# A change to a kernel

A Trainium2 kernel in Tile for eight cores. Each change is traced through the code before it is run; then its result is given, and at the end why.

## The inputs

From the reference program:

~~~python
kernel_name = 'mk_recurrent_d1_jaxref_r8_dbb3de'
_drawn_inputs = setup_float32
def setup_float32(seed: int=0):
    np.random.seed(seed)
    _w = jnp.asarray
    def _L0_attn_setup():
        import jax, jax.numpy as jnp
        import numpy as np
        D_MODEL, NUM_HEADS, D_HEAD, SEQ, BATCH = (128, 16, 64, 512, 1)
        key = jax.random.key(0)
        ks = jax.random.split(key, 5)
        scale = 1.0 / np.sqrt(D_MODEL)
        x = jax.random.normal(ks[0], (BATCH, SEQ, D_MODEL), dtype=jnp.float32)
        W_K = jax.random.normal(ks[1], (NUM_HEADS, D_HEAD, D_MODEL), dtype=jnp.float32) * scale
        W_Q = jax.random.normal(ks[2], (NUM_HEADS, D_HEAD, D_MODEL), dtype=jnp.float32) * scale
        W_V = jax.random.normal(ks[3], (NUM_HEADS, D_HEAD, D_MODEL), dtype=jnp.float32) * scale
        W_O = jax.random.normal(ks[4], (D_MODEL, NUM_HEADS * D_HEAD), dtype=jnp.float32) * scale
        return {'x': x, 'W_K': W_K, 'W_Q': W_Q, 'W_V': W_V, 'W_O': W_O}
    _L0_attn_in = _L0_attn_setup()
    def _L0_ffn_setup():
        import jax, jax.numpy as jnp
        import numpy as np
        HIDDEN = 128
        INTER = 512
        key = jax.random.key(0)
        k1, k2, k3, k4, k5 = jax.random.split(key, 5)
        hidden_states = jax.random.normal(k1, (4, 256, HIDDEN), dtype=jnp.float32)
        W1 = jax.random.normal(k2, (HIDDEN, INTER), dtype=jnp.float32) * (1.0 / np.sqrt(HIDDEN))
        b1 = jax.random.normal(k3, (INTER,), dtype=jnp.float32) * 0.02
        W2 = jax.random.normal(k4, (INTER, HIDDEN), dtype=jnp.float32) * (1.0 / np.sqrt(INTER))
        b2 = jax.random.normal(k5, (HIDDEN,), dtype=jnp.float32) * 0.02
        return {'hidden_states': hidden_states, 'W1': W1, 'b1': b1, 'W2': W2, 'b2': b2}
    _L0_ffn_in = _L0_ffn_setup()
    _d = {'L0_attn_x': _L0_attn_in['x'], 'L0_attn_W_K': _L0_attn_in['W_K'], 'L0_attn_W_Q': _L0_attn_in['W_Q'], 'L0_attn_W_V': _L0_attn_in['W_V'], 'L0_attn_W_O': _L0_attn_in['W_O'], 'L0_ffn_W1': _L0_ffn_in['W1'], 'L0_ffn_b1': _L0_ffn_in['b1'], 'L0_ffn_W2': _L0_ffn_in['W2'], 'L0_ffn_b2': _L0_ffn_in['b2']}
    _x0 = _d['L0_attn_x']
    _d['L0_attn_x'] = jax.random.normal(jax.random.fold_in(jax.random.key(0), 1), (4, 1024, 128), dtype=_x0.dtype)
    del _x0
    return _d
def setup_float32(seed=0):
    import zlib
    import numpy as np
    out = dict(_drawn_inputs(seed))
    spreads = {}
    factors = {'L0_ffn_b1': 8.0, 'L0_ffn_b2': 8.0}
    for name, (base, spread) in spreads.items():
        noise = np.random.default_rng([zlib.crc32(name.encode()), seed]).standard_normal(out[name].shape)
        drawn = base * np.exp(spread * noise) if base else spread * noise
        out[name] = jnp.asarray(drawn.astype(out[name].dtype))
    for name, factor in factors.items():
        out[name] = (out[name] * factor).astype(out[name].dtype)
    return out
def setup_inputs():
    return {k: jnp.asarray(v).astype(jnp.bfloat16) for k, v in setup_float32(0).items()}
~~~

## The kernel

This version passes the check below.

~~~python
import contextlib
import concourse.bass as bass
from concourse import mybir
from concourse.masks import make_identity
BF = mybir.dt.bfloat16
F32 = mybir.dt.float32
ACTF = mybir.ActivationFunctionType
ALU = mybir.AluOpType
ET = mybir.EngineType
def input_shard_spec():
    return {
        "L0_attn_x": (("core_a", "core_b"), None, None),
        "L0_attn_W_K": ("hbm", None, None),
        "L0_attn_W_Q": ("hbm", None, None),
        "L0_attn_W_V": ("hbm", None, None),
        "L0_attn_W_O": (None, "hbm"),
    }
def kernel(tc, ins, outs):
    nc = tc.nc
    x, out = ins["L0_attn_x"], outs[0]
    psum = bass.MemoryType.PSUM
    with (
        contextlib.ExitStack() as ctx,
        tc.tile_pool(name="const", bufs=1) as cp,
        tc.tile_pool(name="work", bufs=2) as wp,
        tc.tile_pool(name="pt", bufs=14) as ptp,
        tc.tile_pool(name="ps_s", bufs=2, space=psum) as ps_s,
        tc.tile_pool(name="ps_z", bufs=2, space=psum) as ps_z,
        tc.tile_pool(name="ps_m", bufs=2, space=psum) as ps_m,
        tc.manual_schedule(engines={ET.PE, ET.Activation, ET.DVE, ET.Pool}),
    ):
        every = [cp.tile([128, 8, 258 if jj == 3 else 256], BF, name=f"every{jj}") for jj in range(4)]
        geve = cp.tile([128, 8, 512], BF, name="geve")
        pid = nc.gpsimd.partition_id()
        cc = ctx.enter_context(
            tc.collective(replica_groups=[list(range(8))], shared_outs=[e[:] for e in every] + [geve[:]], sems=5)
        )
        xs = cp.tile([128, 4, 2, 128], BF, name="xs")
        xv = x[0].rearrange("(j p t) d -> p j t d", p=128, t=2)
        wq = cp.tile([128, 4, 128], BF, name="wq")
        wk = cp.tile([128, 4, 128], BF, name="wk")
        wv = cp.tile([128, 4, 128], BF, name="wv")
        wo = cp.tile([128, 4, 128], BF, name="wo")
        w1 = cp.tile([128, 4, 128], BF, name="w1")
        w2 = cp.tile([128, 4, 128], BF, name="w2")
        b1 = cp.tile([128, 4], BF, name="b1")
        b2 = cp.tile([128, 128], BF, name="b2")
        def wview(name):
            return ins[name][:, :, :].rearrange("n h d -> (n h) d").rearrange("(c p) d -> p c d", p=128)
        wkv, wqv, wvv = wview("L0_attn_W_K"), wview("L0_attn_W_Q"), wview("L0_attn_W_V")
        nc.sync.dma_start(out=xs[:, 0], in_=xv[:, 0])
        nc.sync.dma_start(out=xs[:, 1], in_=xv[:, 1])
        nc.sync.dma_start(out=wk[:, 0], in_=wkv[:, 0])
        nc.sync.dma_start(out=wq[:, 0], in_=wqv[:, 0])
        nc.sync.dma_start(out=xs[:, 2], in_=xv[:, 2])
        nc.sync.dma_start(out=wv[:, 0], in_=wvv[:, 0])
        nc.sync.dma_start(out=xs[:, 3], in_=xv[:, 3])
        for w, v in ((wk, wkv), (wq, wqv), (wv, wvv)):
            nc.sync.dma_start(out=w[:, 1:4], in_=v[:, 1:4])
        nc.sync.dma_start(out=w1[:], in_=ins["L0_ffn_W1"][:, :].rearrange("h (c i) -> h c i", c=4))
        with nc.allow_non_contiguous_dma("small bias loads"):
            nc.sync.dma_start(out=b1[:], in_=ins["L0_ffn_b1"][:].rearrange("(c i) -> i c", c=4))
            nc.sync.dma_start(out=b2[:], in_=ins["L0_ffn_b2"][:].partition_broadcast(128))
        nc.sync.dma_start(out=w2[:], in_=ins["L0_ffn_W2"][:, :].rearrange("(c i) h -> i c h", c=4))
        nc.sync.dma_start(out=wo[:], in_=ins["L0_attn_W_O"][:, :].rearrange("d (c f) -> d c f", c=4))
        eps = cp.tile([128, 1], F32, name="eps")
        nc.vector.memset(eps[:], 1e-5)
        wz = cp.tile([128, 512], BF, name="wz")
        nc.vector.memset(wz[:], 0.0)
        ident = cp.tile([128, 128], BF, name="ident")
        make_identity(nc, ident[:])
        va = cp.tile([128, 8, 8, 65], BF, name="va")
        nc.gpsimd.memset(va[:, :, :, 64:65], 1.0)
        mv = cp.tile([128, 4, 2, 2], F32, name="mv")
        vpe = cp.tile([128, 4, 2], F32, name="vpe")
        cst = cp.tile([128, 3, 4, 2], F32, name="cst")
        nc.gpsimd.memset(cst[:, 0], 1e-5)
        nc.gpsimd.memset(cst[:, 1], -0.5)
        nc.gpsimd.memset(cst[:, 2], -1.0)
        rstd = cp.tile([128, 4, 2], F32, name="rstd")
        xn = cp.tile([128, 4, 2, 128], BF, name="xn")
        xh = cp.tile([128, 4, 2, 128], F32, name="xh")
        def ln_bn(j):
            sts = []
            for t in range(2):
                st = wp.tile([128, 6], F32, name="st", bufs=8)
                nc.vector.bn_stats(out=st[:], in_=xs[:, j, t])
                sts.append(st)
            return sts
        def ln_aggr(j, sts):
            for t in range(2):
                nc.vector.bn_aggr(out=mv[:, j, t], in_=sts[t][:])
        def ln_stat(j):
            ln_aggr(j, ln_bn(j))
        def ln_rstd(a, b):
            nc.gpsimd.tensor_tensor(out=vpe[:, a:b], in0=mv[:, a:b, :, 1], in1=cst[:, 0, a:b], op=ALU.add)
            nc.gpsimd.tensor_tensor(out=rstd[:, a:b], in0=vpe[:, a:b], in1=cst[:, 1, a:b], op=ALU.pow)
        def ln_sqrt(j):
            nc.scalar.activation(vpe[:, j : j + 1], mv[:, j : j + 1, :, 1], ACTF.Sqrt, bias=eps[:])
        def ln_recip(j):
            nc.vector.reciprocal(rstd[:, j : j + 1], vpe[:, j : j + 1])
        nb = cp.tile([128, 4, 2], F32, name="nb")
        def ln_norm_act(j):
            nc.gpsimd.tensor_tensor(out=nb[:, j], in0=mv[:, j, :, 0], in1=rstd[:, j], op=ALU.mult)
            nc.gpsimd.tensor_tensor(out=nb[:, j], in0=nb[:, j], in1=cst[:, 2, j], op=ALU.mult)
            for t in range(2):
                nc.scalar.activation(
                    xn[:, j, t], xs[:, j, t], ACTF.Identity, bias=nb[:, j, t : t + 1], scale=rstd[:, j, t : t + 1]
                )
        def ln_norm(j, eng):
            for t in range(2):
                eng.tensor_scalar(
                    out=xn[:, j, t], in0=xs[:, j, t], scalar1=mv[:, j, t, 0:1], scalar2=rstd[:, j, t : t + 1],
                    op0=ALU.subtract, op1=ALU.mult,
                )
        wkT = cp.tile([128, 4, 128], BF, name="wkT")
        wqT = cp.tile([128, 4, 128], BF, name="wqT")
        wvT = cp.tile([128, 4, 128], BF, name="wvT")
        woT = cp.tile([128, 4, 128], BF, name="woT")
        late = []
        def flush():
            while late:
                late.pop(0)()
        def evict(engine, dst, src):
            if engine == "act":
                nc.scalar.copy(dst, src)
            else:
                nc.vector.tensor_copy(dst, src)
                flush()
        def wtrans(jobs):
            n = sum(b - a for _, _, a, b, _, _ in jobs)
            p = ps_m.tile([128, n, 128], BF, name="wtp", tag="m")
            o = 0
            for src, dst, a, b, scale, engine in jobs:
                for c in range(a, b):
                    nc.tensor.transpose(p[:, o + c - a], src[:, c], ident[:])
                o += b - a
            o = 0
            for src, dst, a, b, scale, engine in jobs:
                if engine == "act":
                    nc.scalar.activation(dst[:, a:b], p[:, o : o + b - a], ACTF.Copy, scale=scale)
                else:
                    nc.vector.tensor_scalar(
                        out=dst[:, a:b], in0=p[:, o : o + b - a], scalar1=scale, scalar2=None, op0=ALU.mult
                    )
                o += b - a
        xnT = cp.tile([128, 1024], BF, name="xnT")
        kq = cp.tile([128, 4, 2, 1024], BF, name="kq")
        def xtrans(jj):
            p = ps_m.tile([128, 2, 128], BF, name="xtp", tag="m")
            for t in range(2):
                nc.tensor.transpose(p[:, t], xn[:, jj, t], ident[:])
            nc.vector.tensor_copy(
                xnT[:, jj * 256 : jj * 256 + 256].rearrange("d (p t) -> d t p", t=2), p[:]
            )
        def kqp(c, jj, e1="dve", e2="dve"):
            p = ps_m.tile([128, 2, 256], F32, name="kqp", tag="m")
            cols = slice(jj * 256, jj * 256 + 256)
            for k, w in enumerate((wkT, wqT)):
                nc.tensor.matmul(p[:, k], w[:, c], xnT[:, cols], start=(k == 0), stop=(k == 1), skip_group_check=True)
            if e1 == e2:
                evict(e1, kq[:, c, :, cols], p[:])
            else:
                evict(e1, kq[:, c, 0, cols], p[:, 0])
                evict(e2, kq[:, c, 1, cols], p[:, 1])
        def v0(jj, engine):
            p = ps_m.tile([128, 2, 128], F32, name="v0p", tag="m")
            for t in range(2):
                kt = 2 * jj + t
                nc.tensor.matmul(
                    p[:, t], xnT[:, kt * 128 : kt * 128 + 128], wvT[:, 0],
                    start=(t == 0), stop=(t == 1), skip_group_check=True,
                )
            evict(engine, va[:, 2 * jj : 2 * jj + 2, 0:2, 0:64], p[:].rearrange("p t (h e) -> p t h e", h=2))
        def vproj(c, half, engine="dve"):
            p = ps_m.tile([128, 4, 128], F32, name="vp", tag="m")
            for i in range(4):
                kt = 4 * half + i
                nc.tensor.matmul(
                    p[:, i], xnT[:, kt * 128 : kt * 128 + 128], wvT[:, c],
                    start=(i == 0), stop=(i == 3), skip_group_check=True,
                )
            evict(
                engine, va[:, 4 * half : 4 * half + 4, 2 * c : 2 * c + 2, 0:64],
                p[:].rearrange("p k (h e) -> p k h e", h=2),
            )
        avg = cp.tile([128, 128], BF, name="avg")
        nc.gpsimd.memset(avg[:], 1.0 / 128.0)
        xnh = cp.tile([128, 512], BF, name="xnh")
        hT = cp.tile([128, 4, 512], BF, name="hT")
        gm = cp.tile([128, 512], BF, name="gm")
        g = cp.tile([128, 2, 512], BF, name="g")
        def ffn_x():
            nc.gpsimd.tensor_copy(out=xnh[:], in_=xnT[:, bass.ds((pid % 2) * 512, 512)])
        def ffn_h(k):
            p = ps_m.tile([128, 512], F32, name="hp", tag="m")
            nc.tensor.matmul(p[:], w1[:, k], xnh[:], start=True, stop=True)
            nc.vector.tensor_scalar(
                out=hT[:, k], in0=p[:], scalar1=b1[:, k : k + 1], scalar2=0.0, op0=ALU.add, op1=ALU.max
            )
            flush()
        def ffn_y(jl):
            p = ps_m.tile([128, 2, 128], F32, name="yp", tag="m")
            nc.tensor.matmul(
                p[:], avg[:], b2[:].unsqueeze(1).to_broadcast([128, 2, 128]), start=True, stop=False, skip_group_check=True
            )
            for t in range(2):
                for k in range(4):
                    hv = hT[:, k, jl * 256 : jl * 256 + 256].rearrange("i (p t) -> i t p", t=2)
                    nc.tensor.matmul(
                        p[:, t], hv[:, t], w2[:, k], start=False, stop=(t == 1 and k == 3), skip_group_check=True
                    )
            th = wp.tile([128, 2, 128], F32, name="th")
            nc.scalar.activation(th[:], p[:], ACTF.Tanh, scale=0.5)
            nc.vector.scalar_tensor_tensor(
                out=gm[:, jl * 256 : jl * 256 + 256].rearrange("p (t d) -> p t d", t=2), in0=th[:], scalar=1.0,
                in1=p[:], op0=ALU.add, op1=ALU.mult,
            )
            flush()
        def g_send():
            inc = cc.remote_dma_broadcast_einops(geve[:], gm[:], remote_sem=cc.sems[4], repeat="R p f -> S p R f")
            cc.wait_inc(cc.sems[4], inc, acquire=[geve[:]])
        def g_take():
            nc.gpsimd.tensor_copy(out=g[:], in_=geve[:, bass.ds((pid // 2) * 2, 2), :])
        units = []
        for c in range(3):
            for jj in range(4):
                units.append((jj, c, [2 * jj, 2 * jj + 1], True))
                for k in range(0, 2 * jj, 2):
                    units.append((jj, c, [k, k + 1], False))
        D = lambda jj: (jj, 3, [2 * jj, 2 * jj + 1], True)
        O = lambda jj, k: (jj, 3, [k, k + 1], False)
        units += [D(2), D(1), D(0), O(2, 0), O(2, 2), O(1, 0), D(3), O(3, 0), O(3, 2), O(3, 4)]
        n = len(units)
        avseq = []
        for c in range(4):
            for jj in range(4) if c < 3 else (0, 2, 1, 3):
                grp = [u for u in range(n) if units[u][0] == jj and units[u][1] == c]
                if c < 3:
                    grp = grp[1:] + grp[:1]
                elif jj == 3:
                    grp = grp[1:3] + grp[:1] + grp[3:]
                for i, u in enumerate(grp):
                    avseq.append((u, i == 0, i == len(grp) - 1))
        pts = {}
        def scores(u):
            jj, c, kts, diag = units[u]
            p = ps_s.tile([128, 2, 512], F32, name="sp", tag="s")
            for i, kt in enumerate(kts):
                q0 = 128 if (diag and i == 1) else 0
                w = 256 - q0
                for hh in range(2):
                    rows = slice(hh * 64, hh * 64 + 64)
                    nc.tensor.matmul(
                        p[:, hh, i * 256 : i * 256 + w],
                        kq[rows, c, 0, kt * 128 : kt * 128 + 128],
                        kq[rows, c, 1, jj * 256 + q0 : jj * 256 + 256],
                        start=(i == 0), stop=(i == 1), skip_group_check=True,
                    )
            pt = ptp.tile([128, 2, 512], BF, name="pt")
            w = 384 if diag else 512
            nc.scalar.activation(pt[:, :, 0:w], p[:, :, 0:w], ACTF.Exp, scale=0.125)
            pts[u] = pt
            if u > 3:
                mask(u)
        def mask(u):
            pt = pts[u]
            if units[u][3]:
                v = pt[:].rearrange("p h (s q) -> p h s q", s=2)[:, :, :, 0:128]
                nc.gpsimd.affine_select(
                    out=v, in_=v, pattern=[[0, 2], [0, 2], [1, 128]], compare_op=ALU.is_ge, fill=0.0,
                    base=0, channel_multiplier=-1,
                )
        cur = {}
        rden = cp.tile([128, 4, 4, 2, 2], F32, name="rden")
        zsb = {}
        ztb = {}
        minet = [cp.tile([128, 258 if jj == 3 else 256], BF, name=f"mine{jj}") for jj in range(4)]
        ok = cp.tile([128, 64], F32, name="ok")
        def certify():
            r = rden[:].rearrange("p c j t h -> p (c j t h)")
            nc.vector.tensor_scalar(out=ok[:], in0=r, scalar1=1e-30, scalar2=None, op0=ALU.is_ge)
            nc.vector.scalar_tensor_tensor(out=ok[:], in0=r, scalar=1e30, in1=ok[:], op0=ALU.is_le, op1=ALU.mult)
            nc.vector.tensor_reduce(out=minet[3][:, 256:257], in_=ok[:], op=ALU.min, axis=mybir.AxisListType.X)
            nc.vector.tensor_copy(minet[3][:, 257:258], minet[3][:, 256:257])
        def av(u, first, last):
            jj, c, kts, diag = units[u]
            if first:
                cur["z"] = ps_z.tile([128, 2, 2, 65], F32, name="zp", tag="z")
            z = cur["z"]
            pt = pts.pop(u)
            st = first
            for i, kt in enumerate(kts):
                for hh in range(2):
                    for t in range(2):
                        if diag and i == 1:
                            if t == 0:
                                continue
                            lhs = pt[:, hh, 256:384]
                        else:
                            lhs = pt[:, hh, i * 256 + t * 128 : i * 256 + t * 128 + 128]
                        nc.tensor.matmul(
                            z[:, t, hh], lhs, va[:, kt, 2 * c + hh], start=st, stop=last and i == 1,
                            skip_group_check=True,
                        )
                        st = False
            if last:
                if c not in zsb:
                    zsb[c] = wp.tile([128, 4, 2, 2, 64], BF, name="zs")
                r = rden[:, c, jj]
                nc.vector.reciprocal(r, z[:, :, :, 64])
                if c == 3 and jj == 3:
                    certify()
                late.append(
                    lambda: nc.vector.tensor_tensor(
                        out=zsb[c][:, jj], in0=z[:, :, :, 0:64],
                        in1=r.unsqueeze(3).to_broadcast([128, 2, 2, 64]), op=ALU.mult,
                    )
                )
        def ztrans(c, a, b):
            flush()
            if c not in ztb:
                ztb[c] = cp.tile([128, 4, 256], BF, name=f"zt{c}")
            p = ps_m.tile([128, b - a, 2, 128], BF, name="ztp", tag="m")
            for jj in range(a, b):
                for t in range(2):
                    nc.tensor.transpose(p[:, jj - a, t], zsb[c][:, jj, t].rearrange("p h e -> p (h e)"), ident[:])
            nc.vector.tensor_copy(ztb[c][:, a:b], p[:].rearrange("p j t q -> p j (t q)"))
        sems = list(cc.sems)
        ops = {}
        def outproj_a(jj):
            p = ps_m.tile([128, 2, 128], F32, name="op", tag="m")
            ops[jj] = p
            for c in range(3):
                for t in range(2):
                    zv = ztb[c][:, jj].rearrange("f (p t) -> f t p", t=2)
                    nc.tensor.matmul(
                        p[:, t], zv[:, t], woT[:, c], start=(c == 0 and t == 0), stop=False, skip_group_check=True
                    )
        def outproj_b(jj, send=True):
            p = ops.pop(jj)
            for t in range(2):
                zv = ztb[3][:, jj].rearrange("f (p t) -> f t p", t=2)
                nc.tensor.matmul(p[:, t], zv[:, t], woT[:, 3], start=False, stop=(t == 1), skip_group_check=True)
            sg = wp.tile([128, 2, 128], F32, name="sg")
            nc.vector.tensor_tensor(
                out=sg[:], in0=p[:],
                in1=g[:, jj // 2, (jj % 2) * 256 : (jj % 2) * 256 + 256].rearrange("p (t d) -> p t d", t=2), op=ALU.mult,
            )
            mine = minet[jj]
            nc.vector.tensor_tensor(
                out=mine[:, 0:256].rearrange("p (t d) -> p t d", t=2), in0=sg[:], in1=xh[:, jj], op=ALU.add
            )
            if not send:
                return
            inc = cc.remote_dma_broadcast_einops(every[jj][:], mine[:], remote_sem=sems[jj], repeat="R p f -> S p R f")
            cc.wait_inc(sems[jj], inc, acquire=[every[jj][:]])
        def finish(jj):
            ob = wp.tile([128, 4, 256], BF, name="ob", bufs=4)
            ev = every[jj][:, :, 0:256].rearrange("p (b h) f -> p b h f", h=2)
            ov = out[:, jj * 256 : jj * 256 + 256, :].rearrange("b (p t) d -> p b (t d)", t=2)
            for h in ((slice(0, 2), slice(2, 4)) if jj == 3 else (slice(0, 4),)):
                nc.vector.tensor_tensor(out=ob[:, h], in0=ev[:, h, 0], in1=ev[:, h, 1], op=ALU.add)
                nc.sync.dma_start(out=ov[:, h], in_=ob[:, h])
        warm = ps_z.tile([128, 512], F32, name="warm", tag="z")
        def dummy(k):
            for _ in range(k):
                nc.tensor.matmul(warm[:], wz[:, 0:128], wz[:], start=True, stop=True)
        dummy(7)
        ln_stat(0)
        ln_sqrt(0)
        st1 = ln_bn(1)
        ln_recip(0)
        ln_aggr(1, st1)
        ln_sqrt(1)
        ln_norm(0, nc.vector)
        ln_recip(1)
        wtrans([(wk, wkT, 0, 1, 1.0, "act"), (wq, wqT, 0, 1, 1.0, "act")])
        nc.scalar.preload_act_table_set("exp_and_others")
        xtrans(0)
        ln_norm(1, nc.vector)
        dummy(1)
        kqp(0, 0)
        xtrans(1)
        wtrans([(wv, wvT, 0, 1, 1.0, "act")])
        st2 = ln_bn(2)
        scores(0)
        wtrans([(wk, wkT, 1, 4, 1.0, "act")])
        kqp(0, 1)
        ln_aggr(2, st2)
        ln_rstd(2, 3)
        ln_stat(3)
        v0(0, "dve")
        ln_norm(2, nc.vector)
        scores(1)
        ln_rstd(3, 4)
        scores(2)
        dummy(1)
        xtrans(2)
        ln_norm(3, nc.vector)
        kqp(0, 2)
        wtrans([(wq, wqT, 1, 4, 1.0, "act")])
        xtrans(3)
        scores(3)
        v0(1, "dve")
        kqp(0, 3)
        scores(4)
        kqp(1, 0)
        for u in (0, 1, 2, 3):
            mask(u)
        ffn_x()
        nc.gpsimd.tensor_scalar(out=xh[:], in0=xs[:], scalar1=0.5, scalar2=0.0, op0=ALU.mult, op1=ALU.add)
        zq = []
        state = {"a": 0, "s": 5}
        F = [
            lambda: v0(2, "dve"), lambda: kqp(1, 1),
            lambda: wtrans([(wv, wvT, 1, 4, 1.0, "act"), (wo, woT, 0, 4, 0.5, "act")]),
            lambda: v0(3, "dve"), lambda: kqp(1, 2), lambda: vproj(1, 0),
            lambda: kqp(1, 3), lambda: vproj(1, 1),
            lambda: ffn_h(0), lambda: kqp(2, 0), lambda: ffn_h(1), lambda: kqp(2, 1), lambda: ffn_h(2),
            lambda: kqp(2, 2), lambda: ffn_h(3), lambda: kqp(2, 3), lambda: vproj(2, 0), lambda: vproj(2, 1),
            lambda: ffn_y(0), lambda: kqp(3, 0), lambda: ffn_y(1), lambda: kqp(3, 1), lambda: (kqp(3, 2), g_send()),
            lambda: kqp(3, 3), lambda: vproj(3, 0), lambda: (vproj(3, 1), g_take()),
        ]
        NF = [2, 3, 2, 2] + [2] * 9
        def pop():
            if F and state["f"] > 0:
                state["f"] -= 1
                F.pop(0)()
        while state["s"] < 31:
            lim = state["s"] - 2
            state["f"] = NF.pop(0) if NF else 0
            q, zq[:] = list(zq), []
            pop()
            k = 0
            while state["a"] < n and avseq[state["a"]][0] < lim and k < 2:
                u, first, last = avseq[state["a"]]
                av(u, first, last)
                state["a"] += 1
                k += 1
                if last:
                    zq.append(units[u][:2])
                if k == 1:
                    pop()
                    for jj, c in q:
                        if jj == 3:
                            ztrans(c, 0, 4)
                    q = []
            while F and state["f"] > 0:
                pop()
            flush()
            for _ in range(2):
                scores(state["s"])
                state["s"] += 1
        while F:
            pop() if state["f"] > 0 else F.pop(0)()
        todo = []
        fin = []
        def outb(jj):
            outproj_b(jj)
            fin.append(jj)
            if len(fin) > 2:
                finish(fin.pop(0))
        def step():
            if todo:
                todo.pop(0)()
        while state["a"] < n:
            s = state["s"]
            if s < n:
                scores(s)
                state["s"] += 1
            step()
            lim = s - 1 if s < n else n
            while state["a"] < n and avseq[state["a"]][0] < lim:
                u, first, last = avseq[state["a"]]
                av(u, first, last)
                state["a"] += 1
                if last:
                    flush()
                    jj, c = units[u][:2]
                    if c < 3:
                        if jj == 3:
                            todo.append(lambda c=c: ztrans(c, 0, 4))
                    else:
                        todo.append(lambda jj=jj: (ztrans(3, jj, jj + 1), outproj_a(jj)))
                        todo.append(lambda jj=jj: outb(jj))
            if len(todo) > 3:
                step()
        while todo:
            step()
        for jj in fin:
            finish(jj)
        ones = cp.tile([128, 1], BF, name="ones")
        nc.vector.memset(ones[:], 1.0)
        fp = ps_m.tile([1, 8], F32, name="fp", tag="m")
        nc.tensor.matmul(fp[:], ones[:], every[3][:, :, 256], start=True, stop=True)
        fsum = cp.tile([1, 1], F32, name="fsum")
        nc.vector.tensor_reduce(out=fsum[:], in_=fp[:], op=ALU.add, axis=mybir.AxisListType.X)
        bad = cp.tile([1, 1], mybir.dt.int32, name="bad")
        nc.vector.tensor_scalar(out=bad[:], in0=fsum[:], scalar1=1023.5, scalar2=None, op0=ALU.is_lt)
        badv = nc.values_load(bad[0:1, 0:1], min_val=0, max_val=1)
        ctx.close()
        with tc.If(badv < 1):
            for c in range(4):
                zf = cp.tile([128, 8, 2, 64], BF, name=f"zf{c}")
                for hh in range(2):
                    rows = slice(hh * 64, hh * 64 + 64)
                    for qt in range(8):
                        nk = qt * 128 + 128
                        p = ps_s.tile([128, 1024], F32, name="fs", tag="s")
                        for k0 in range(0, nk, 512):
                            k1 = min(nk, k0 + 512)
                            nc.tensor.matmul(
                                p[:, k0:k1], kq[rows, c, 1, qt * 128 : qt * 128 + 128], kq[rows, c, 0, k0:k1],
                                start=True, stop=True,
                            )
                        sc = wp.tile([128, 1024], F32, name="fsc")
                        nc.vector.tensor_copy(sc[:, 0:nk], p[:, 0:nk])
                        if nk < 1024:
                            nc.vector.memset(sc[:, nk:1024], -1e10)
                        nc.gpsimd.affine_select(
                            out=sc[:, nk - 128 : nk], in_=sc[:, nk - 128 : nk], pattern=[[-1, 128]],
                            compare_op=ALU.is_ge, fill=-1e10, base=0, channel_multiplier=1,
                        )
                        mx = wp.tile([128, 1], F32, name="fmx")
                        nc.vector.tensor_reduce(out=mx[:], in_=sc[:], op=ALU.max, axis=mybir.AxisListType.X)
                        nc.vector.tensor_scalar(out=mx[:], in0=mx[:], scalar1=-0.125, scalar2=None, op0=ALU.mult)
                        pr = wp.tile([128, 1024], BF, name="fpr")
                        den = wp.tile([128, 1], F32, name="fden")
                        nc.scalar.activation(pr[:], sc[:], ACTF.Exp, bias=mx[:], scale=0.125, accum_out=den[:])
                        nc.vector.reciprocal(den[:], den[:])
                        tp = ps_m.tile([128, 8, 128], BF, name="ftp", tag="m")
                        for kt in range(8):
                            nc.tensor.transpose(tp[:, kt], pr[:, kt * 128 : kt * 128 + 128], ident[:])
                        pT = wp.tile([128, 8, 128], BF, name="fpT")
                        nc.vector.tensor_copy(pT[:], tp[:])
                        z = ps_z.tile([128, 64], F32, name="fz", tag="z")
                        for kt in range(8):
                            nc.tensor.matmul(
                                z[:], pT[:, kt], va[:, kt, 2 * c + hh, 0:64], start=(kt == 0), stop=(kt == 7)
                            )
                        nc.vector.tensor_scalar(
                            out=zf[:, qt, hh], in0=z[:], scalar1=den[:], scalar2=None, op0=ALU.mult
                        )
                zsb[c] = zf[:].rearrange("p (j t) h e -> p j t h e", t=2)
                ztrans(c, 0, 4)
            for jj in range(4):
                outproj_a(jj)
                outproj_b(jj, send=False)
            with tc.collective(replica_groups=[list(range(8))], shared_outs=[e[:] for e in every], sems=4) as c2:
                for jj in range(4):
                    inc = c2.remote_dma_broadcast_einops(
                        every[jj][:], minet[jj][:], remote_sem=c2.sems[jj], repeat="R p f -> S p R f"
                    )
                    c2.wait_inc(c2.sems[jj], inc, acquire=[every[jj][:]])
            for jj in range(4):
                finish(jj)
~~~

## The check

Each version is built for the chip and then run in the instruction-level simulator with its race detector on. The run must end, and the outputs must be finite and agree with the reference within bounds. A version can fail by a data race, a semaphore race, a deadlock, NaN or inf, wrong values, a read of memory that it has not written, or a refusal by the build. The simulator fills memory that was never written with NaN and refuses most reads of bytes that still belong to an earlier tile. Tile gives a tile its slot at its first write; tiles of one tag take their slots in the order in which the code first writes them, while other ready work may be reordered; a deadlock over slots is found when the kernel is built.

## Change 1, to the kernel above

~~~diff
--- before.py
+++ after.py
@@ -30,6 +30,7 @@
         tc.manual_schedule(engines={ET.PE, ET.Activation, ET.DVE, ET.Pool}),
     ):
         every = [cp.tile([128, 8, 258 if jj == 3 else 256], BF, name=f"every{jj}") for jj in range(4)]
+        minet = [cp.tile([128, 258 if jj == 3 else 256], BF, name=f"mine{jj}") for jj in range(4)]
         geve = cp.tile([128, 8, 512], BF, name="geve")
         pid = nc.gpsimd.partition_id()
         cc = ctx.enter_context(
@@ -243,6 +244,11 @@
                 for i, u in enumerate(grp):
                     avseq.append((u, i == 0, i == len(grp) - 1))
         pts = {}
+        gsc = cp.tile([128, 4], F32, name="gsc")
+        shift = cp.tile([128, 1], F32, name="shift")
+        nc.gpsimd.memset(shift[:], -40.0)
+        one = cp.tile([128, 128], BF, name="one")
+        nc.gpsimd.memset(one[:], 1.0)
         def scores(u):
             jj, c, kts, diag = units[u]
             p = ps_s.tile([128, 2, 512], F32, name="sp", tag="s")
@@ -259,7 +265,7 @@
                     )
             pt = ptp.tile([128, 2, 512], BF, name="pt")
             w = 384 if diag else 512
-            nc.scalar.activation(pt[:, :, 0:w], p[:, :, 0:w], ACTF.Exp, scale=0.125)
+            nc.scalar.activation(pt[:, :, 0:w], p[:, :, 0:w], ACTF.Exp, bias=shift[:], scale=gsc[:, c : c + 1])
             pts[u] = pt
             if u > 3:
                 mask(u)
@@ -275,14 +281,41 @@
         rden = cp.tile([128, 4, 4, 2, 2], F32, name="rden")
         zsb = {}
         ztb = {}
-        minet = [cp.tile([128, 258 if jj == 3 else 256], BF, name=f"mine{jj}") for jj in range(4)]
         ok = cp.tile([128, 64], F32, name="ok")
+        gok = cp.tile([128, 1], F32, name="gok")
         def certify():
             r = rden[:].rearrange("p c j t h -> p (c j t h)")
-            nc.vector.tensor_scalar(out=ok[:], in0=r, scalar1=1e-30, scalar2=None, op0=ALU.is_ge)
+            nc.vector.tensor_scalar(out=ok[:], in0=r, scalar1=1e-30, scalar2=gok[:], op0=ALU.is_ge, op1=ALU.mult)
             nc.vector.scalar_tensor_tensor(out=ok[:], in0=r, scalar=1e30, in1=ok[:], op0=ALU.is_le, op1=ALU.mult)
             nc.vector.tensor_reduce(out=minet[3][:, 256:257], in_=ok[:], op=ALU.min, axis=mybir.AxisListType.X)
             nc.vector.tensor_copy(minet[3][:, 257:258], minet[3][:, 256:257])
+        ga = [cp.tile([128, 2, 128], BF, name=f"ga{c}") for c in range(4)]
+        gq = cp.tile([128, 4], F32, name="gq")
+        gqb = cp.tile([128, 4], BF, name="gqb")
+        def gate_a(c):
+            p = ps_s.tile([128, 2, 512], F32, name="gap", tag="s")
+            for hh in range(2):
+                rows = slice(hh * 64, hh * 64 + 64)
+                nc.tensor.matmul(p[:, hh, 0:128], wq[rows, c], wk[rows, c], start=True, stop=True)
+            nc.vector.tensor_copy(ga[c][:], p[:, :, 0:128])
+        def gate_b(c):
+            p = ps_m.tile([128, 2, 128], F32, name="gbp", tag="m")
+            for hh in range(2):
+                nc.tensor.matmul(
+                    p[:, hh], ga[c][:, hh], ga[c][:, hh], start=(hh == 0), stop=(hh == 1), skip_group_check=True
+                )
+            junk = wp.tile([128, 2, 128], F32, name="gjunk")
+            nc.scalar.activation(junk[:], p[:], ACTF.Square, accum_out=gq[:, c : c + 1])
+        def gate_c(c):
+            nc.vector.tensor_copy(gqb[:, c : c + 1], gq[:, c : c + 1])
+            p = ps_m.tile([128, 1], F32, name="gcp", tag="m")
+            nc.tensor.matmul(p[:], one[:], gqb[:, c : c + 1], start=True, stop=True)
+            nc.vector.tensor_scalar(
+                out=gsc[:, c : c + 1], in0=p[:], scalar1=1700.0, scalar2=0.125, op0=ALU.is_le, op1=ALU.mult
+            )
+        def gate_all():
+            nc.vector.tensor_reduce(out=gok[:], in_=gsc[:], op=ALU.min, axis=mybir.AxisListType.X)
+            nc.vector.tensor_scalar(out=gok[:], in0=gok[:], scalar1=8.0, scalar2=None, op0=ALU.mult)
         def av(u, first, last):
             jj, c, kts, diag = units[u]
             if first:
@@ -378,10 +411,13 @@
         wtrans([(wk, wkT, 0, 1, 1.0, "act"), (wq, wqT, 0, 1, 1.0, "act")])
         nc.scalar.preload_act_table_set("exp_and_others")
         xtrans(0)
+        gate_a(0)
         ln_norm(1, nc.vector)
         dummy(1)
+        gate_b(0)
         kqp(0, 0)
         xtrans(1)
+        gate_c(0)
         wtrans([(wv, wvT, 0, 1, 1.0, "act")])
         st2 = ln_bn(2)
         scores(0)
@@ -415,19 +451,22 @@
         F = [
             lambda: v0(2, "dve"), lambda: kqp(1, 1),
             lambda: wtrans([(wv, wvT, 1, 4, 1.0, "act"), (wo, woT, 0, 4, 0.5, "act")]),
-            lambda: v0(3, "dve"), lambda: kqp(1, 2), lambda: vproj(1, 0),
+            lambda: v0(3, "dve"), lambda: gate_b(1), lambda: kqp(1, 2), lambda: gate_c(1), lambda: vproj(1, 0),
             lambda: kqp(1, 3), lambda: vproj(1, 1),
-            lambda: ffn_h(0), lambda: kqp(2, 0), lambda: ffn_h(1), lambda: kqp(2, 1), lambda: ffn_h(2),
+            lambda: ffn_h(0), lambda: gate_b(2), lambda: kqp(2, 0), lambda: gate_c(2), lambda: ffn_h(1), lambda: kqp(2, 1), lambda: ffn_h(2),
             lambda: kqp(2, 2), lambda: ffn_h(3), lambda: kqp(2, 3), lambda: vproj(2, 0), lambda: vproj(2, 1),
-            lambda: ffn_y(0), lambda: kqp(3, 0), lambda: ffn_y(1), lambda: kqp(3, 1), lambda: (kqp(3, 2), g_send()),
+            lambda: gate_b(3), lambda: ffn_y(0), lambda: (gate_c(3), gate_all()), lambda: kqp(3, 0), lambda: ffn_y(1), lambda: kqp(3, 1), lambda: (kqp(3, 2), g_send()),
             lambda: kqp(3, 3), lambda: vproj(3, 0), lambda: (vproj(3, 1), g_take()),
         ]
-        NF = [2, 3, 2, 2] + [2] * 9
+        NF = [3, 3, 3, 3, 3, 3, 2, 2, 2, 3, 3, 2, 2]
         def pop():
             if F and state["f"] > 0:
                 state["f"] -= 1
                 F.pop(0)()
+        gates = {5: 1, 13: 2, 19: 3}
         while state["s"] < 31:
+            if state["s"] in gates:
+                gate_a(gates.pop(state["s"]))
             lim = state["s"] - 2
             state["f"] = NF.pop(0) if NF else 0
             q, zq[:] = list(zq), []
@@ -490,10 +529,8 @@
             step()
         for jj in fin:
             finish(jj)
-        ones = cp.tile([128, 1], BF, name="ones")
-        nc.vector.memset(ones[:], 1.0)
         fp = ps_m.tile([1, 8], F32, name="fp", tag="m")
-        nc.tensor.matmul(fp[:], ones[:], every[3][:, :, 256], start=True, stop=True)
+        nc.tensor.matmul(fp[:], one[:, 0:1], every[3][:, :, 256], start=True, stop=True)
         fsum = cp.tile([1, 1], F32, name="fsum")
         nc.vector.tensor_reduce(out=fsum[:], in_=fp[:], op=ALU.add, axis=mybir.AxisListType.X)
         bad = cp.tile([1, 1], mybir.dt.int32, name="bad")
@@ -501,48 +538,55 @@
         badv = nc.values_load(bad[0:1, 0:1], min_val=0, max_val=1)
         ctx.close()
         with tc.If(badv < 1):
+            zf = cp.tile([128, 4, 8, 2, 64], BF, name="zf")
+            tri = cp.tile([128, 1920], F32, name="tri")
+            low = cp.tile([128, 1920], F32, name="low")
+            nc.vector.memset(tri[:], 1.0)
+            nc.gpsimd.affine_select(
+                out=tri[:], in_=tri[:], pattern=[[-1, 1920]], compare_op=ALU.is_ge, fill=0.0, base=896,
+                channel_multiplier=1,
+            )
+            nc.vector.tensor_scalar(out=low[:], in0=tri[:], scalar1=-1.0, scalar2=1e10, op0=ALU.add, op1=ALU.mult)
+            kqh = cp.tile([64, 4, 2, 1024], BF, name="kqh")
+            nc.sync.dma_start(out=kqh[:], in_=kq[64:128])
+            with tc.For_i(0, 32) as it:
+                c, qt = it // 8, it % 8
+                for hh in range(2):
+                    p = ps_s.tile([128, 1024], F32, name="fs", tag="s")
+                    kv = (kqh[:] if hh else kq[0:64]).rearrange("r c k n -> r (c k n)")
+                    for k0 in (0, 512):
+                        nc.tensor.matmul(
+                            p[:, k0 : k0 + 512], kv[:, bass.ds(c * 2048 + 1024 + qt * 128, 128)],
+                            kv[:, bass.ds(c * 2048 + k0, 512)], start=True, stop=True,
+                        )
+                    sc = wp.tile([128, 1024], F32, name="fsc")
+                    nc.vector.tensor_tensor(out=sc[:], in0=p[:], in1=tri[:, bass.ds(896 - qt * 128, 1024)], op=ALU.mult)
+                    nc.vector.tensor_tensor(out=sc[:], in0=sc[:], in1=low[:, bass.ds(896 - qt * 128, 1024)], op=ALU.add)
+                    mx = wp.tile([128, 1], F32, name="fmx")
+                    nc.vector.tensor_reduce(out=mx[:], in_=sc[:], op=ALU.max, axis=mybir.AxisListType.X)
+                    nc.vector.tensor_scalar(out=mx[:], in0=mx[:], scalar1=-0.125, scalar2=None, op0=ALU.mult)
+                    pr = wp.tile([128, 1024], BF, name="fpr")
+                    den = wp.tile([128, 1], F32, name="fden")
+                    nc.scalar.activation(pr[:], sc[:], ACTF.Exp, bias=mx[:], scale=0.125, accum_out=den[:])
+                    nc.vector.reciprocal(den[:], den[:])
+                    tp = ps_m.tile([128, 8, 128], BF, name="ftp", tag="m")
+                    for kt in range(8):
+                        nc.tensor.transpose(tp[:, kt], pr[:, kt * 128 : kt * 128 + 128], ident[:])
+                    pT = wp.tile([128, 8, 128], BF, name="fpT")
+                    nc.vector.tensor_copy(pT[:], tp[:])
+                    z = ps_z.tile([128, 64], F32, name="fz", tag="z")
+                    for kt in range(8):
+                        vv = va[:, kt].rearrange("p i e -> p (i e)")
+                        nc.tensor.matmul(
+                            z[:], pT[:, kt], vv[:, bass.ds((c * 2 + hh) * 65, 64)], start=(kt == 0), stop=(kt == 7)
+                        )
+                    zv = zf[:].rearrange("p c q h e -> p (c q h e)")
+                    nc.vector.tensor_scalar(
+                        out=zv[:, bass.ds(c * 1024 + qt * 128 + hh * 64, 64)], in0=z[:], scalar1=den[:], scalar2=None,
+                        op0=ALU.mult,
+                    )
             for c in range(4):
-                zf = cp.tile([128, 8, 2, 64], BF, name=f"zf{c}")
-                for hh in range(2):
-                    rows = slice(hh * 64, hh * 64 + 64)
-                    for qt in range(8):
-                        nk = qt * 128 + 128
-                        p = ps_s.tile([128, 1024], F32, name="fs", tag="s")
-                        for k0 in range(0, nk, 512):
-                            k1 = min(nk, k0 + 512)
-                            nc.tensor.matmul(
-                                p[:, k0:k1], kq[rows, c, 1, qt * 128 : qt * 128 + 128], kq[rows, c, 0, k0:k1],
-                                start=True, stop=True,
-                            )
-                        sc = wp.tile([128, 1024], F32, name="fsc")
-                        nc.vector.tensor_copy(sc[:, 0:nk], p[:, 0:nk])
-                        if nk < 1024:
-                            nc.vector.memset(sc[:, nk:1024], -1e10)
-                        nc.gpsimd.affine_select(
-                            out=sc[:, nk - 128 : nk], in_=sc[:, nk - 128 : nk], pattern=[[-1, 128]],
-                            compare_op=ALU.is_ge, fill=-1e10, base=0, channel_multiplier=1,
-                        )
-                        mx = wp.tile([128, 1], F32, name="fmx")
-                        nc.vector.tensor_reduce(out=mx[:], in_=sc[:], op=ALU.max, axis=mybir.AxisListType.X)
-                        nc.vector.tensor_scalar(out=mx[:], in0=mx[:], scalar1=-0.125, scalar2=None, op0=ALU.mult)
-                        pr = wp.tile([128, 1024], BF, name="fpr")
-                        den = wp.tile([128, 1], F32, name="fden")
-                        nc.scalar.activation(pr[:], sc[:], ACTF.Exp, bias=mx[:], scale=0.125, accum_out=den[:])
-                        nc.vector.reciprocal(den[:], den[:])
-                        tp = ps_m.tile([128, 8, 128], BF, name="ftp", tag="m")
-                        for kt in range(8):
-                            nc.tensor.transpose(tp[:, kt], pr[:, kt * 128 : kt * 128 + 128], ident[:])
-                        pT = wp.tile([128, 8, 128], BF, name="fpT")
-                        nc.vector.tensor_copy(pT[:], tp[:])
-                        z = ps_z.tile([128, 64], F32, name="fz", tag="z")
-                        for kt in range(8):
-                            nc.tensor.matmul(
-                                z[:], pT[:, kt], va[:, kt, 2 * c + hh, 0:64], start=(kt == 0), stop=(kt == 7)
-                            )
-                        nc.vector.tensor_scalar(
-                            out=zf[:, qt, hh], in0=z[:], scalar1=den[:], scalar2=None, op0=ALU.mult
-                        )
-                zsb[c] = zf[:].rearrange("p (j t) h e -> p j t h e", t=2)
+                zsb[c] = zf[:, c].rearrange("p (j t) h e -> p j t h e", t=2)
                 ztrans(c, 0, 4)
             for jj in range(4):
                 outproj_a(jj)
~~~

### Trace

1. Hunks in order.
 - `minet` moves up, before `tc.collective`; same names and shapes.
 - `gsc` [128,4], `shift` (-40), and `one` [128,128] are new; the latter two are written by Pool memsets.
 - The Exp gets `bias=shift[:]` and `scale=gsc[:, c : c + 1]`.
 - `certify` multiplies by the new `gok`.
 - New tiles `ga[c]`, `gq`, `gqb`, and functions `gate_a` (PSUM tag "s"), `gate_b` and `gate_c` (tag "m"), and `gate_all`.
 - Prologue: `gate_a(0)`, `gate_b(0)`, `gate_c(0)` are inserted.
 - `F` gains `gate_b`/`gate_c` for c = 1..3; `NF` is replaced; `gates = {5: 1, 13: 2, 19: 3}` calls `gate_a`.
 - `ones` becomes `one[:, 0:1]`.
 - The fallback inside `tc.If` becomes a `For_i` over 32 trips with `tri`, `low`, `kqh`, one `zf`.

2. `minet`. The writers are still `outproj_b` and `certify`, called later; the broadcasts read afterwards. The same bytes under the same names exist earlier in the pool. Moving an allocation adds no access.

3. Operands of the gates. `gate_a` multiplies `wq[rows, c]` by `wk[rows, c]`: both have 64 partitions at the same start, as `kq[rows, ...]` has in `scores`. The output `p[:, hh, 0:128]` lies at byte offset 0 or 2048, so each head has its own bank and `start=True` on both clears nothing of the other. `gate_b` puts two heads in one bank of tag "m" with start only on hh = 0; the second finds clear bits and overwrites, as the Trainium skill's page on PSUM allows for disjoint columns. The Square reads all 256 columns after both matmuls. These operands are legal.

4. Is the threshold passed by the drawn weights? `A = Wq^T Wk` per head with entries of variance 1/128 and 64 rows. The quantity is tr((A^T A)^2). The eigenvalue moments of the two 64x64 Gram matrices are about 1 and 1.5, giving about 64 * (1.5 + 1.5 - 1) = 128 per head, 256 for two. 256 <= 1700, so `gsc` = 0.125 and `gok` = 1.

5. Does -40 harm values? Logits have spread near 1, so pt is near exp(-40) = 4e-18, which is representable in bf16. The denominator's reciprocal is at most around 1e18 or a little more, below 1e30, so `certify` passes. The shift cancels in `z * r`.

6. Prologue order for c = 0. `gate_a(0)` writes `ga[0]`, then `gate_b(0)` reads it and writes `gq[:, 0:1]`, then `gate_c(0)` writes `gsc[:, 0:1]`, then `scores(0)` reads it. Each producer is traced before its consumer; Tile supplies the waits. `one` and `shift` are memset when the definitions are traced, before all of these.

7. The order for c = 1..3 depends on F, NF and `gates`. F by index: 0 v0(2), 1 kqp(1,1), 2 wtrans, 3 v0(3), 4 gate_b(1), 5 kqp(1,2), 6 gate_c(1), 7 vproj(1,0), 8 kqp(1,3), 9 vproj(1,1), 10 ffn_h(0), 11 gate_b(2), 12 kqp(2,0), 13 gate_c(2), 14 ffn_h(1), 15 kqp(2,1), 16 ffn_h(2), 17 kqp(2,2), 18 ffn_h(3), 19 kqp(2,3), 20 and 21 vproj(2,·), 22 gate_b(3), 23 ffn_y(0), 24 gate_c(3) with gate_all, 25 kqp(3,0), through 31: 32 entries.
 NF = 3,3,3,3,3,3,2,2,2,3,3,2,2. Each trip exhausts its quota, since `while F and state["f"] > 0: pop()` runs before the scores. Cumulative pops: 3, 6, 9, 12, 15, 18, 20, 22, 24, 27, 30, 32.

8. Running the trips; `s` starts at 5 and rises by 2.
 - s = 5: `gate_a(1)`; F 0-2; scores 5, 6.
 - s = 7: F 3-5, including `gate_b(1)`, after its `gate_a(1)`; scores 7, 8.
 - s = 9: F 6-8, including `gate_c(1)`; scores 9, 10. Unit 10 is the first with c = 1 (c = 0 has 1+2+3+4 = 10 units), so `gsc[:, 1:2]` is written in time.
 - s = 11: 11 is not in `gates`. F 9-11: vproj(1,1), ffn_h(0), `gate_b(2)`.
 - s = 13: `gate_a(2)` is called, then F 12-14, including `gate_c(2)`.

9. Is `ga[2]` written anywhere before s = 11? Its sole writer is `nc.vector.tensor_copy(ga[c][:], p[:, :, 0:128])` in `gate_a(c)`, called with c = 2 only through `gates.pop(13)`. `gate_b(2)` at s = 11 runs `nc.tensor.matmul(p[:, hh], ga[c][:, hh], ga[c][:, hh], ...)`. This reads bytes under a name that nothing has written: `ga2` is its own tile of a `bufs=1` pool, with no memset. Dependency tracking follows the traced order, so the later write becomes a write after the read and cannot supply the data. PE is also in `manual_schedule`, so its order stays as traced.

10. Could the average pop count be lower in that trip, delaying index 11? The quota at the fourth trip is `NF.pop(0)` = 3, and the final `while` drains it whatever the `av` loop does. Nine pops precede. Index 11 falls in this trip with no slack.

11. c = 3: `gate_a(3)` at s = 19; `gate_b(3)` is index 22, first of the trip s = 21 (pops 22, 23). `gate_c(3)` is index 24, at s = 23; the first unit of c = 3, number 30, is scored at s = 29. `certify` comes much later than `gate_all`. This group is in order, and `gsc[:, 2:3]` would also precede unit 20 (s = 19); only its contents come from the bad read.

12. The rest, briefly. `one[:, 0:1]` holds the same ones as the old `ones`. In the fallback, `zv` index c*1024 + qt*128 + hh*64 matches `zf` [128,4,8,2,64]; `tri` slices start at 896 - qt*128 and end by 1920. `kqh` is loaded before the loop. Nothing there precedes the read in step 9.

13. Weighing: the read of `ga[2]` two scores ahead of its write is certain on every schedule, since trace order fixes it. The expected failure is a read of memory never written, whether refused directly or seen as NaN in `gate_b(2)`'s operand; the direct name of the fault is the unwritten read. NaN further on would be a consequence of it.

Verdict before the run: it reads memory that it has not written, or goes out of bounds (chance of passing: 4 in 100).

### Result

The version read memory that it had not written, or went out of bounds.

~~~text
concourse.bass_interp.WorkerFailure: Worker process crashed during simulation: 1 (exit code 1), 2 (exit code 1), 3 (exit code 1), 4 (exit code 1), 5 (exit code 1), 6 (exit code 1), 7 (exit code 1), 8 (exit code 1)
Worker 1 raised RuntimeError: Attempt to read data for sbuf tensor ga2_195 (id: 53) accessed memory that's uninitialized
(The other workers' errors are in this exception's `raised`, and on stderr.)
~~~

## Trying a fix

Step 9 found it: the message's tensor `ga2_195` is the tile `ga2`, read by `gate_b(2)` at s = 11 before `gates` calls `gate_a(2)` at s = 13. The repair must put `gate_a(2)` first; key 11 does so without moving the other fillers. Gates 0, 1 and 3 are ordered.

~~~diff
--- before.py
+++ after.py
@@ -464,5 +464,5 @@
                 state["f"] -= 1
                 F.pop(0)()
-        gates = {5: 1, 13: 2, 19: 3}
+        gates = {5: 1, 11: 2, 19: 3}
         while state["s"] < 31:
             if state["s"] in gates:
~~~

At s = 11 `gate_a(2)` now fills `ga2` before the pops of indices 9 to 11, the last being `gate_b(2)`. Index 13 still writes `gsc[:, 2:3]` before unit 20. The PSUM tile of tag "s" only comes one trip earlier, between units 10 and 11, with no added tile. The run stopped early, so later values, `gate_all`, `certify` and the final branch remain untested; that is the main risk. Chance of passing: 88 in 100.

The patched version passed the check.

The run confirms the cure: with `gate_a(2)` at s = 11 the patched version passed, though it was not run on a chip. It keeps the whole gate and takes nothing out; the copy for `ga[2]` comes one trip sooner, ahead of that trip's fillers. No other gate needed moving. The pass does not prove any other hunk alone.

## Why change 1 failed

The deciding rule, that memory must be written before it is read, comes from the check and the message. Tile orders accesses as the code issues them, so a copy issued after its reader only becomes a write after that read. Before the change no such pair existed: the Exp took the constant `scale=0.125`, and neither the `ga` tiles nor `gates` were there.

A chip was not run: there the gate for c = 2 would be computed from whatever bytes lay in `ga[2]`, so `gsc[:, 2:3]` would say nothing of that chunk's weights and a pass in `gok` could not be trusted.

The trace in hindsight. Steps 8 and 9 decided it: the hand-run of `NF` against `gates` and the search for writers of `ga[2]`. Both hold on recount.

One phrase in step 7 is false: "Each trip exhausts its quota". `NF` sums to 34 and `F` has 32 entries, so at s = 29 the quota is 2 while `F` is already empty; the step's cumulative row stops at 32 and omits that thirteenth trip. The finding does not depend on it.

Step 13 left open how the fault would show: the simulator refused the read itself. The orders for c = 1 and c = 3 in steps 8 and 11 hold on recount, and the patched version passed with both left as they were.

To carry over. When a change splits a computation between a queue of closures and a separate trigger table keyed on a loop counter, run both by hand with the per-trip quotas and check that each producer's call comes before its consumer's pop.
